# A change to a kernel

A Trainium2 kernel in raw Bass for eight cores. Each change is traced through the code before it is run; then its result is given, and at the end why.

## The inputs

From the reference program:

~~~python
kernel_name = 'mk_audio_tower_d1_tok_audfeat1024_r4_edd173'
~~~

The reference program's inputs, by name, type and shape, before any split over the cores:

~~~text
x: float32 [128, 250, 256]
L0_tok_w: float32 [256, 256]
L0_attn_time_maa_x: float32 [256]
L0_attn_time_maa_wkvrg: float32 [5, 256]
L0_attn_tm_w1: float32 [256, 160]
L0_attn_tm_w2: float32 [5, 32, 256]
L0_attn_time_decay: float32 [256]
L0_attn_td_w1: float32 [256, 64]
L0_attn_td_w2: float32 [64, 256]
L0_attn_time_faaaa: float32 [16, 16]
L0_attn_Wr: float32 [256, 256]
L0_attn_Wk: float32 [256, 256]
L0_attn_Wv: float32 [256, 256]
L0_attn_Wg: float32 [256, 256]
L0_attn_Wo: float32 [256, 256]
L0_attn_ln_w: float32 [256]
L0_attn_ln_b: float32 [256]
L0_ffn_combine_weights: float32 [2048, 8]
L0_ffn_top_idx: int32 [512, 8]
L0_ffn_W1: float32 [8, 256, 1024]
L0_ffn_b1: float32 [8, 1024]
L0_ffn_W2: float32 [8, 1024, 256]
L0_ffn_b2: float32 [8, 256]
~~~

## The kernel

This version passes the check below. Parts that the changes do not touch are left out, as marked.

~~~python
from contextlib import ExitStack
import concourse.bass as bass
from concourse import mybir
F32 = mybir.dt.float32
I32 = mybir.dt.int32
BF16 = mybir.dt.bfloat16
ALU = mybir.AluOpType
ACT = mybir.ActivationFunctionType
AX_X = mybir.AxisListType.X
P = 128
C = 256
NC = C // P
T = 125
B = 128
NCORES = 8
BL = B // NCORES
EPS = 1e-5
SIZES = (4, 4, 4, 4)
NG = len(SIZES)
assert sum(SIZES) == BL
STARTS = tuple(sum(SIZES[:g]) * T for g in range(NG))
GB = max(SIZES)
GT = GB * T
K = 16
HEADS = P // K
LORA = 32
NMIX = 5
DW = 64
UNITS = NC * K
BATCH = 4
BATCHES = UNITS // BATCH
QUAD = 32
VREP_RING, KV_RING, RING, RS_RING = 4, 3, 4, 10
PADS, MADE = 3, 6
E, CAP, FF, NTOK = 8, 512, 1024, 2048
NF = FF // P
TPE = CAP // P
NQ = E * NF
HID_RING, H_BANKS = 4, 2
EARLY = 5
MOE = "moe"
MSEQ = -(-NTOK // T)
MFULL = MSEQ // NCORES
MT = MFULL * T + NTOK - (MSEQ - 1) * T
MTILES = -(-MT // P)
PLACES = 104
PASSES = -(-MT // PLACES)
assert PLACES <= P
assert MSEQ == NCORES * MFULL + 1 and MT <= STARTS[NG - 2]
COL = {"maa_x": 0, "maa": NC, "decay": NC * 6, "u": NC * 7, "ln_w": NC * 8, "ln_b": NC * 9}
NPAR = NC * 10
AHEAD_SLOT = {"tok0": 17, "tok1": 18, "mean": 21, "var": 25}
AHEAD_STEP = {"diff": 10, "gate": 20, "cent": 23, "xn": 28, "sx": 28, "xxx": 30}
SOONER = {1: 8}
FRONT_SLOT = {"m": 0, "m4": 1, "td": 6, "ww0": 8, "ww1": 8, "k0": 10, "k1": 11, "v0": 13, "v1": 14, "r0": 15, "r1": 16,
              "g0": 22, "g1": 23,
              **{f"delta{f}{c}": (3, 5, 7, 9, 12)[f] for f in range(NMIX) for c in range(NC)}}
RUK_SLOT = {"ruk0": 24, "ruk1": 26}
SCAN_SLOT = {"var0": 27}
TAIL_SLOT = {"var1": 9, "out0": 18, "out1": 20}
TAKE_0, TAKE_1 = 23, 7
YLAG = 5
FRONT_BANKS, TAIL_BANKS = 5, 1
NORM_WALK, FIRST_STEP_WALK, STEP_LAG = NG, NG + 1, -2
NORM_SLOT = {"mean": 2, "var": 7, "turn0": 14, "turn1": 15, "turn2": 16}
GATHER_AT, TAKE_STEP, SCATTER_AT, LISTS_STEP = 1, 2, 4, 1
MATCH_STEP = 5
LAYER_LAG = 2
STEPS, STEP_SLOTS = 1, 1
def walks():
    def at(g):
        return g if 0 <= g < NG else None
    return [(at(s + 1), at(s), at(s - 1), at(s - 2)) for s in range(-1, NG + 3)]
def steps_of(n, u):
    at = (n - FIRST_STEP_WALK) * UNITS + u - STEP_LAG
    return [q for q in range(at * STEPS // STEP_SLOTS, (at + 1) * STEPS // STEP_SLOTS) if 0 <= q < NQ]
def ahead_at(step, g):
    return (AHEAD_SLOT | AHEAD_STEP)[step] - SOONER.get(g, 0)
def pe_uses(kind):
    uses = []
    for n, (ahead, front, scan, tail) in enumerate(walks()):
# ... lines 82 to 101 left out
FRONT_TURN = {(use, g): n for n, (_, _, use, g) in enumerate(pe_uses("front"))}
TAIL_TURN = {(use, g): n for n, (_, _, use, g) in enumerate(pe_uses("tail"))}
def value_of(u):
    return u % BATCH * (K // BATCH) + u % K // BATCH
def lora_rows(f):
    first = f * LORA if f < NMIX - 1 else (f - 1) * LORA
    return slice(first, first + LORA)
def wait(eng, sem, value):
    if value > 0:
        eng.wait_ge(sem, value)
def tower(nc, d):
    with ExitStack() as ctx:
        def sb(name, shape, dt=F32):
            return ctx.enter_context(nc.sbuf_tensor(name, shape, dt))
        def ps(name):
            return ctx.enter_context(nc.psum_tensor(name, [P, 512], F32))
        def sem(name):
            return ctx.enter_context(nc.semaphore(name))
# ... lines 120 to 123 left out
        td_w2 = sb("td_w2", [P, C])
        head_u = sb("head_u", [P, NC, P])
        head_mean = sb("head_mean", [P, P])
        head_to_value = sb("head_to_value", [P, P])
        value_sum = sb("value_sum", [P, K // BATCH, QUAD])
# ... lines 129 to 133 left out
        def ahead_part(first, chunks):
            return ahead_buf[:, first * GT:(first + chunks) * GT].rearrange("p (c n) -> p c n", n=GT)
# ... lines 136 to 146 left out
        x_f = sb("x_f", [P, NMIX, NC, GT])
        rk = m_buf[:, 0:NC * GT].rearrange("p (c n) -> p c n", n=GT)
        w_s = sb("w_s", [P, 2, NC, GB, T])
        k_s = sb("k_s", [P, 2, NC, GT])
        r_s = sb("r_s", [P, 2, NC, GB, T])
        v_f = sb("v_f", [P, 2, NC, GT])
        gate = sb("gate", [P, 2, NC, GT])
        y_now = sb("y_now", [P, 2, NC, GT])
        vrep = sb("vrep", [P, VREP_RING, GT])
        kv = sb("kv", [P, KV_RING, GT])
        state = sb("state", [P, RING, GT + 1])
        rs = sb("rs", [P, RS_RING, GT])
        y = sb("y", [P, 2, NC, GT])
        y_sq = sb("y_sq", [P, NC, GT])
        params = sb("params", [P, NPAR])
        ident = sb("ident", [P, P])
        slots = sb("slots", [P, P])
        slot_col = sb("slot_col", [P, 1])
# ... lines 165 to 169 left out
        row_of = sb("row_of", [P, E, E], BF16)
        pos8 = sb("pos8", [E, MT])
        scale8 = sb("scale8", [E, MT])
        pos_t = sb("pos_t", [P, MTILES, E])
        most8 = sb("most8", [E, 1])
        most = sb("most", [1, 1])
# ... lines 176 to 178 left out
        same = flat_f[:, 0:E * TPE * MT // 2].bitcast(BF16).rearrange("p (t n) -> p t n", n=MT)
# ... lines 180 to 190 left out
        o_rows = m_buf[:, 2 * C:4 * C].rearrange("p (s n) -> p s n", s=2)
        pick = sx[:].rearrange("p c n -> p (c n)")[:, 0:2 * MTILES * PLACES] \
            .rearrange("p (s j n) -> p s j n", s=2, j=MTILES)
        spread = xn[:].rearrange("p c b t -> p (c b t)")[:, 0:2 * MT].rearrange("p (s n) -> p s n", s=2)
        front_bank = [ps(f"front{n}") for n in range(FRONT_BANKS)]
        tail_bank = [ps(f"tail{n}") for n in range(TAIL_BANKS)]
        y_ps = [ps(f"y_ps{n}") for n in range(NC)]
        h_banks, o_bank, sum_banks = front_bank[0:H_BANKS], front_bank[2], front_bank[3:5]
        params_ready = sem("params_ready")
        lists_ready = sem("lists_ready")
        biases_ready = sem("biases_ready")
        picks_made = sem("picks_made")
        same_ready = sem("same_ready")
# ... lines 204 to 206 left out
        turned = sem("turned")
        turned_read = sem("turned_read")
# ... lines 209 to 247 left out
        xf_ready = sem("xf_ready")
        xw_ready = sem("xw_ready")
        decay_ready = sem("decay_ready")
        r_copied = sem("r_copied")
        vrep_loaded = [sem(f"vrep_loaded{n}") for n in range(VREP_RING)]
        kv_ready = sem("kv_ready")
        scanned = sem("scanned")
        rs_ready = sem("rs_ready")
        y_part = sem("y_part")
        y_read = sem("y_read")
        y_squared = sem("y_squared")
        yrstd_ready = sem("yrstd_ready")
        yn_ready = sem("yn_ready")
# ... lines 261 to 265 left out
        def place(use, g):
            if (use, g) in FRONT_TURN:
                turn, n = divmod(FRONT_TURN[use, g], FRONT_BANKS)
                return front_bank[n], turn, front_filled[n], front_read[n]
            turn, n = divmod(TAIL_TURN[use, g], TAIL_BANKS)
            return tail_bank[n], turn, tail_filled[n], tail_read[n]
        def bank_of(use, g):
            return place(use, g)[0]
        def read_sem(use, g):
            return place(use, g)[3]
        def free(eng, use, g):
            _, turn, _, read = place(use, g)
            wait(eng, read, turn)
        def filled(eng, use, g):
            _, turn, fill, _ = place(use, g)
            wait(eng, fill, turn + 1)
        def was_read(eng, use, g):
            _, turn, _, read = place(use, g)
            wait(eng, read, turn + 1)
        def cols(g):
            return MT if g == MOE else SIZES[g] * T
        def by_seq(ap):
            return ap.rearrange("p (b t) -> p b t", t=T)
        def moe_cols(g):
            return min(max(MT - STARTS[g], 0), cols(g))
        def stores(count):
            return sum(moe_cols(g) < cols(g) for g in range(max(count, 0)))
        w1_dram = d["W1"].rearrange("e (c p) f -> e p c f", p=P)
        w2_dram = d["W2"].rearrange("e (n p) c -> e p n c", p=P)
        def rows_of(j):
            return min(P, MT - j * P)
        def load_w1(eng, e):
            eng.dma_start(w1[:, e % 2], w1_dram[e % E]).then_inc(w_loaded[e % 2], 16)
        def load_w2(eng, e):
            eng.dma_start(w2[:, e % 2], w2_dram[e % E]).then_inc(w_loaded[e % 2], 16)
        def load_lists(eng, e):
            for wide, source in ((scale_wide, scale8), (pos_wide, pos8)):
                eng.dma_start(wide[:, e % 2, :],
                              source[e % E:e % E + 1, :].unsqueeze(1).to_broadcast([1, P, MT])) \
                    .then_inc(lists_wide[e % 2], 16)
        def if_overflow(engine):
            engine.wait_ge(flag_ready, 1)
            return engine.If(engine.value_load(overflow[0:1, 0:1], min_val=0, max_val=1) > 0)
        block = ctx.enter_context(nc.Block())
        def each_slot(eng_slot):
            for n, stages in enumerate(walks()):
                for u in range(UNITS):
                    eng_slot(n, u, *stages)
        def load_x(eng, g):
            eng.dma_start(x_in[:, :, 0:cols(g)], x_dram[:, :, STARTS[g]:STARTS[g] + cols(g)]).then_inc(x_loaded, 16)
        def load_square(eng, tile, name, done):
            eng.dma_start(tile[:], d[name].rearrange("(c p) n -> p c n", p=P)).then_inc(done, 16)
        SMALL = 1 + NMIX + 2 + 4
        def make_diff(engine, g):
            engine.tensor_tensor(diff[:, :, 0:cols(g)], x_in[:, 0:NC, 0:cols(g)], x_in[:, NC:2 * NC, 0:cols(g)],
                                 ALU.subtract).then_inc(diff_ready, 1)
        def make_sx(engine, g):
            for c in range(NC):
                last = engine.tensor_tensor(by_seq(sx[:, c, 0:cols(g)]), xn[:, c, 0:SIZES[g], 0:T],
                                            xn[:, c, 0:SIZES[g], 1:T + 1], ALU.subtract)
            last.then_inc(sx_ready, 1)
        @block.sync
        def _(sp):
# ... lines 329 to 331 left out
            sp.dma_start(own_w, d["own_w"]).then_inc(lists_ready, 16)
            sp.dma_start(ident[:], d["ident"]).then_inc(lists_ready, 16)
            load_square(sp, tm_w1, "tm_w1", small_ready)
            sp.wait_ge(zeroed, PADS)
            for f in range(NMIX):
                sp.dma_start(tm_w2[lora_rows(f), f, :], d["tm_w2"][f * LORA:(f + 1) * LORA, :]).then_inc(small_ready, 16)
            sp.dma_start(td_w1[:, :, 0:DW], d["td_w1"].rearrange("(c p) n -> p c n", p=P)).then_inc(small_ready, 16)
            sp.dma_start(td_w2[0:DW, :], d["td_w2"]).then_inc(small_ready, 16)
            load_square(sp, w_k, "Wk", big_ready)
            load_square(sp, w_r, "Wr", big_ready)
            sp.dma_start(slots[:], d["slots"]).then_inc(biases_ready, 16)
            sp.dma_start(slot_col[:], d["slot_col"]).then_inc(biases_ready, 16)
            sp.dma_start(b1[:], d["b1"].rearrange("p (e n) -> p e n", e=E)).then_inc(biases_ready, 16)
            sp.dma_start(b2[:], d["b2"]).then_inc(biases_ready, 16)
            def spread_values(u, g):
                c, v = u // K, value_of(u)
                if u == 0:
                    was_read(sp, "v0", g)
                    was_read(sp, "v1", g)
                wait(sp, kv_ready, g * UNITS + u - VREP_RING + 1)
                rows = v_f[v * HEADS:(v + 1) * HEADS, g % 2, c, 0:cols(g)]
                sp.dma_start(vrep[:, u % VREP_RING, 0:cols(g)], rows.unsqueeze(1).to_broadcast([HEADS, K, cols(g)])) \
                    .then_inc(vrep_loaded[u % VREP_RING], 16)
            def slot(n, u, ahead, front, scan, tail):
                if scan is not None:
                    spread_values(u, scan)
                if n == NORM_WALK and u == 8:
                    sp.wait_ge(xn_ready, NG)
                    sp.wait_ge(res_ready, NG)
                    filled(sp, "m4", NG - 1)
                    for e in range(2):
                        load_w2(sp, e)
                if n == NORM_WALK:
                    for e, use in enumerate(("r1", "g1")):
                        if u == FRONT_SLOT[use] + 3:
                            filled(sp, use, NG - 1)
                            load_w1(sp, e)
                if n == NORM_WALK and u == FRONT_SLOT["g1"] + 4:
                    sp.wait_ge(pos_ready, 1)
                    sp.wait_ge(moe_xn_ready, 1)
                    for e in range(2):
                        load_lists(sp, e)
                for q in steps_of(n, u):
                    e, step = divmod(q, NF)
                    if step == LISTS_STEP and 1 <= e < E - 1:
                        sp.wait_ge(spread_made, e)
                        load_lists(sp, e + 1)
            each_slot(slot)
            sp.wait_ge(moe_summed, NC)
            sp.dma_start(out_dram[:, :, 0:MT], h_moe[:]).then_inc(moe_stored, 16)
            sp.wait_ge(moe_stored, 16)
        @block.tensor
        def _(pe):
            pe.wait_ge(made, MADE)
            pe.wait_ge(tok_ready, 16)
            def dense(use, g, weights, moving):
                bank, _, fill, _ = place(use, g)
                free(pe, use, g)
                for i in range(NC):
                    last = nc.tensor.matmul(bank[:, 0:cols(g)], weights(i), moving(i)[:, 0:cols(g)],
                                            start=(i == 0), stop=(i == NC - 1))
                last.then_inc(fill, 1)
            def single(use, g, weights, moving):
                bank, _, fill, _ = place(use, g)
                free(pe, use, g)
                nc.tensor.matmul(bank[:, 0:cols(g)], weights, moving[:, 0:cols(g)], start=True, stop=True) \
                    .then_inc(fill, 1)
            def choose_rows():
                pe.wait_ge(picks_made, E + 1)
                for t in range(E * TPE):
                    if t % TPE == 0:
                        pe.wait_ge(same_ready, t // TPE + 1)
                    last = nc.tensor.matmul(y_ps[0][0:E, 0:MT], row_of[:, t // TPE, :], same[:, t, :],
                                            start=(t == 0), stop=(t == E * TPE - 1))
                last.then_inc(counted, 1)
            def turn_places():
                pe.wait_ge(pos_ready, 1)
                for j in range(MTILES):
                    rows = slice(j * P, j * P + rows_of(j))
                    nc.tensor.transpose(y_ps[1][0:rows_of(j), j * E:(j + 1) * E], pos8[:, rows], ident[0:E, 0:E])
                at = MTILES * E
                nc.tensor.transpose(y_ps[1][0:1, at:at + E], most8[:], ident[0:E, 0:E]).then_inc(turned, 1)
            def norm_use(use, g):
                bank, _, fill, _ = place(use, g)
                if use == "mean":
                    for group in range(NG):
                        if moe_cols(group):
                            was_read(pe, "out0", group)
                            was_read(pe, "out1", group)
                    dense(use, g, lambda i: mean_w[:], lambda i: h_moe[:, i, :])
                elif use == "var":
                    pe.wait_ge(moe_squared, 1)
                    dense(use, g, lambda i: mean_w[:], lambda i: moe_sq[:, i, :])
                else:
                    j = int(use[-1])
                    pe.wait_ge(moe_xn_ready, 1)
                    free(pe, use, g)
                    for i in range(NC):
                        last = nc.tensor.transpose(bank[0:rows_of(j), i * P:(i + 1) * P],
                                                   moe_xn[:, i, j * P:j * P + rows_of(j)], ident[:])
                    last.then_inc(fill, 1)
            def gather(e):
                pe.wait_ge(pick_ready, e + 1)
                if e == 0:
                    for j in range(MTILES):
                        was_read(pe, f"turn{j}", MOE)
                bank, _, fill, _ = place(f"gather{e}", MOE)
                free(pe, f"gather{e}", MOE)
                for i in range(NC):
                    for j in range(MTILES):
                        last = nc.tensor.matmul(bank[:, i * PLACES:(i + 1) * PLACES], x_rows[:, j, i * P:(i + 1) * P],
                                                pick[:, e % 2, j, :], start=(j == 0), stop=(j == MTILES - 1))
                last.then_inc(fill, 1)
            def first_layer(q):
                e, n = divmod(q, NF)
                if n == 0:
                    pe.wait_ge(w_loaded[e % 2], 32 * (e // 2 + 1))
                    was_read(pe, f"gather{e}", MOE)
                wait(pe, hid_ready, q - H_BANKS + 1)
                for i in range(NC):
                    last = nc.tensor.matmul(h_banks[q % H_BANKS][:, 0:PLACES], w1[:, e % 2, i, n * P:(n + 1) * P],
                                            x_got[:, e % 2, i * PLACES:(i + 1) * PLACES],
                                            start=(i == 0), stop=(i == NC - 1))
                last.then_inc(h_filled, 1)
            def second_layer(q):
                e, n = divmod(q, NF)
                pe.wait_ge(hid_ready, q + 1)
                if n == 0:
                    wait(pe, o_ready, e)
                nc.tensor.matmul(o_bank[0:PLACES, 0:C], hid[:, q % HID_RING, :], w2[:, e % 2, n, :],
                                 start=(n == 0), stop=(n == NF - 1)).then_inc(hid_used, 1)
            def scatter(e):
                if e == 0:
                    pe.wait_ge(biases_ready, 16 * 4)
                    for c in range(NC):
                        nc.tensor.matmul(sum_banks[c][:, 0:MT], b2[:, c * P:(c + 1) * P], scale8[:], start=True,
                                         stop=False, skip_group_check=True)
                pe.wait_ge(o_ready, e + 1)
                pe.wait_ge(spread_made, e + 1)
                for c in range(NC):
                    last = nc.tensor.matmul(sum_banks[c][:, 0:MT], o_rows[:, e % 2, c * P:(c + 1) * P],
                                            spread[:, e % 2, :], start=False, stop=True, skip_group_check=True)
                last.then_inc(scattered, 1)
            def expert_step(q):
                e, n = divmod(q, NF)
                if q == 0:
                    gather(0)
                first_layer(q)
                if n == GATHER_AT and e + 1 < E:
                    gather(e + 1)
                if q >= LAYER_LAG:
                    second_layer(q - LAYER_LAG)
                if n == SCATTER_AT and e > 0:
                    scatter(e - 1)
                if q == NQ - 1:
                    for late in range(NQ - LAYER_LAG, NQ):
                        second_layer(late)
                    scatter(e)
# ... lines 490 to 525 left out
            def tail_use(use, g):
                c = int(use[-1])
                if use in ("ruk0", "ruk1"):
                    was_read(pe, f"r{c}", g)
                    single(use, g, head_u[:, c, :], rk[:, c, :])
                elif use in ("var0", "var1"):
                    wait(pe, y_squared, g * NC + c + 1)
                    single(use, g, head_mean[:], y_sq[:, c, :])
                else:
                    wait(pe, z_ready, g * NC + NC)
                    dense(use, g, lambda i: w_o[:, i, c * P:(c + 1) * P], lambda i: y[:, g % 2, i, :])
            def sum_keys(b, g):
                c, j = divmod(b, K // BATCH)
                wait(pe, rs_ready, g * UNITS + (b + 1) * BATCH)
                if j == 0:
                    wait(pe, y_read, g * NC + c - 1)
                for q in range(BATCH):
                    u = b * BATCH + q
                    last = nc.tensor.matmul(y_ps[c][q * QUAD:(q + 1) * QUAD, 0:cols(g)], value_sum[:, j, :],
                                            rs[:, (g * UNITS + u) % RS_RING, 0:cols(g)], start=(j == 0),
                                            stop=(j == K // BATCH - 1))
                last.then_inc(y_part, 1)
            uses = [(n, slot, use, g, kind, f) for kind, f in (("front", front_use), ("tail", tail_use))
                    for n, slot, use, g in pe_uses(kind)]
            def slot(n, u, ahead, front, scan, tail):
                if n == 0 and u == AHEAD_SLOT["var"] + 1:
                    choose_rows()
                if n == 1 and u == FRONT_SLOT["m4"] + 1:
                    turn_places()
                b, off = divmod(u - YLAG, BATCH)
                if off == BATCH - 1:
                    if b >= 0 and scan is not None:
                        sum_keys(b, scan)
                    if b < 0 and tail is not None:
                        sum_keys(BATCHES + b, tail)
                for walk, at, use, g, kind, emit in uses:
                    if (walk, at) == (n, u):
                        if g != MOE:
                            emit(use, g)
                        elif kind == "front":
                            norm_use(use, g)
                for q in steps_of(n, u):
                    expert_step(q)
# ... lines 569 to 579 left out
        def _(dve):
            nc.vector.memset(tm_w2[:], 0.0).then_inc(zeroed, 1)
            nc.vector.memset(td_w1[:], 0.0).then_inc(zeroed, 1)
            nc.vector.memset(td_w2[:], 0.0).then_inc(zeroed, 1)
            nc.vector.memset(mean_w[:], 1.0 / C).then_inc(made, 1)
            nc.vector.memset(eps4[:], 4 * EPS).then_inc(made, 1)
# ... lines 586 to 590 left out
            def set_up():
# ... lines 592 to 597 left out
                by_head = w_v[:].rearrange("p i (o v h) -> p (i o) h v", o=NC, h=HEADS)
                nc.vector.tensor_reduce(w_v_sum[:], by_head, AX_X, ALU.add).then_inc(w_v_summed, 1)
                dve.wait_ge(w_v_summed, 1)
                for n in range(NC * NC):
# ... lines 602 to 605 left out
            def compare_lists(first, last_expert):
                if first == 0:
                    dve.wait_ge(lists_ready, 16 * 4)
                    nc.vector.tensor_copy(idx_f[:], idx[:]).then_inc(count_step, 1)
                    dve.wait_ge(count_step, 1)
                for t in range(first * TPE, last_expert * TPE):
                    last = nc.vector.tensor_scalar(same[:, t, :], ids, idx_f[:, t:t + 1], None, ALU.is_equal)
                    if t % TPE == TPE - 1:
                        last.then_inc(same_ready, 1)
            def place_rows():
                dve.wait_ge(counted, 1)
                count = y_ps[0][0:E, 0:MT]
                nc.vector.memset(ones8, 1.0).then_inc(count_step, 1)
                nc.vector.tensor_tensor(scale8[:], count, own_w, ALU.mult).then_inc(count_step, 1)
                nc.vector.tensor_scalar(present, count, 1.0, None, ALU.min).then_inc(count_step, 1)
                dve.wait_ge(count_step, 4)
                nc.vector.tensor_tensor_scan(places, ones8, present, 0.0, ALU.mult, ALU.add).then_inc(count_step, 1)
                dve.wait_ge(count_step, 5)
                nc.vector.tensor_tensor(places, places, present, ALU.mult).then_inc(count_step, 1)
                dve.wait_ge(count_step, 6)
                nc.vector.tensor_reduce(most8[:], places, AX_X, ALU.max)
                nc.vector.tensor_scalar(pos8[:], places, -1.0, None, ALU.add).then_inc(pos_ready, 1)
            def take_places():
                nc.vector.memset(pos_t[:], -1.0).then_inc(turned_read, 1)
                dve.wait_ge(turned, 1)
                dve.wait_ge(turned_read, 1)
                for j in range(MTILES):
                    rows = rows_of(j)
                    nc.vector.tensor_copy(pos_t[0:rows, j, :], y_ps[1][0:rows, j * E:(j + 1) * E])
                at = MTILES * E
                nc.vector.tensor_reduce(most[:], y_ps[1][0:1, at:at + E], AX_X, ALU.max).then_inc(turned_read, 1)
                dve.wait_ge(turned_read, 2)
                nc.vector.tensor_scalar(overflow[:], most[:], float(PLACES), None, ALU.is_gt).then_inc(flag_ready, 1)
            def make_pick(e):
                if e >= 2:
                    filled(dve, f"gather{e - 2}", MOE)
                for j in range(MTILES):
                    last = nc.vector.tensor_scalar(pick[:, e % 2, j, :], slots[:, 0:PLACES],
                                                   pos_t[:, j, e % E:e % E + 1], None,
                                                   ALU.is_equal)
                last.then_inc(pick_ready, 1)
            def make_spread(e):
                dve.wait_ge(lists_wide[e % 2], 32 * (e // 2 + 1))
                wait(dve, scattered, e - 1)
                nc.vector.scalar_tensor_tensor(spread[:, e % 2, :], pos_wide[:, e % 2, :], slot_col[:],
                                               scale_wide[:, e % 2, :], ALU.is_equal, ALU.mult) \
                    .then_inc(spread_made, 1)
            def expert_step(q):
                e, n = divmod(q, NF)
                if n == MATCH_STEP:
                    make_spread(e)
                    if e + 2 < E:
                        make_pick(e + 2)
            def multiply(u, g):
                c = u // K
                if u == 0:
                    was_read(dve, "k0", g)
                    was_read(dve, "k1", g)
                count = g * UNITS + u
                wait(dve, vrep_loaded[u % VREP_RING], 16 * (count // VREP_RING + 1))
                wait(dve, scanned, count - KV_RING + 1)
                nc.vector.tensor_tensor(kv[:, (g * UNITS + u) % KV_RING, 0:cols(g)], vrep[:, u % VREP_RING, 0:cols(g)],
                                        k_s[:, g % 2, c, 0:cols(g)], ALU.mult).then_inc(kv_ready, 1)
            def scan_unit(u, g):
                if u == 0:
                    wait(dve, decay_ready, g * NC + NC)
                wait(dve, kv_ready, g * UNITS + u + 1)
                wait(dve, rs_ready, g * UNITS + u + 1 - RING)
                w = w_s[:, g % 2, u // K, 0:SIZES[g]].rearrange("p b t -> p (b t)")
                nc.vector.tensor_tensor_scan(state[:, u % RING, 1:cols(g) + 1], w,
                                             kv[:, (g * UNITS + u) % KV_RING, 0:cols(g)],
                                             0.0, ALU.mult, ALU.add).then_inc(scanned, 1)
            def take_y(c, g):
                wait(dve, y_part, g * BATCHES + (c + 1) * (K // BATCH))
                if g > 1:
                    filled(dve, "out1", g - 2)
                nc.vector.tensor_tensor(y[:, g % 2, c, 0:cols(g)], y_ps[c][:, 0:cols(g)], y_now[:, g % 2, c, 0:cols(g)],
                                        ALU.add).then_inc(y_read, 1)
            def normalise(c, g):
                wait(dve, yrstd_ready, g * NC + c + 1)
                nc.vector.tensor_tensor(y[:, g % 2, c, 0:cols(g)], y[:, g % 2, c, 0:cols(g)], y_sq[:, c, 0:cols(g)],
                                        ALU.mult).then_inc(yn_ready, 1)
            def slot(n, u, ahead, front, scan, tail):
# ... lines 689 to 714 left out
                if n == FIRST_STEP_WALK and u == 0:
                    filled(dve, "ruk1", NG - 1)
                    nc.vector.memset(o_rows[P - QUAD:, :, :], 0.0).then_inc(outputs_padded, 1)
                for q in steps_of(n, u):
                    expert_step(q)
                if scan is not None:
                    multiply(u, scan)
                    if u >= 1:
                        scan_unit(u - 1, scan)
                if u == 0 and tail is not None:
                    scan_unit(UNITS - 1, tail)
                if scan is not None:
                    if u == TAKE_0:
                        take_y(0, scan)
                    if u == SCAN_SLOT["var0"] + 3:
                        normalise(0, scan)
                if tail is not None:
                    g = tail
                    if u == TAKE_1:
                        take_y(1, g)
# ... lines 735 to 757 left out
                if front is not None:
# ... lines 759 to 778 left out
                    for c in range(NC):
# ... lines 780 to 786 left out
                        if u == RUK_SLOT[f"ruk{c}"] + 1:
# ... lines 788 to 790 left out
                            nc.vector.tensor_tensor(y_now[:, g % 2, c, 0:cols(g)], bank_of(use, g)[:, 0:cols(g)],
                                                    v_f[:, g % 2, c, 0:cols(g)], ALU.mult).then_inc(read_sem(use, g), 1)
                if ahead is not None:
                    g = ahead
# ... lines 795 to 845 left out
        def _(pool):
            nc.gpsimd.memset(row_of[:], 0.0).then_inc(picks_made, 1)
            nc.gpsimd.memset(x_rows[:], 0.0).then_inc(rows_zeroed, 1)
            pool.wait_ge(picks_made, 1)
            for e in range(E):
                nc.gpsimd.memset(row_of[:, e, e:e + 1], 1.0).then_inc(picks_made, 1)
            pool.wait_ge(made, MADE)
            def read_state(u, g):
                wait(pool, scanned, g * UNITS + u + 1)
                if u == 0:
                    wait(pool, r_copied, g * NC + NC)
                wait(pool, y_part, (g * UNITS + u - RS_RING) // BATCH + 1)
                r = r_s[:, g % 2, u // K, 0:SIZES[g]].rearrange("p b t -> p (b t)")
                nc.gpsimd.tensor_tensor(rs[:, (g * UNITS + u) % RS_RING, 0:cols(g)], r,
                                        state[:, u % RING, 0:cols(g)], ALU.mult) \
                    .then_inc(rs_ready, 1)
            def slot(n, u, ahead, front, scan, tail):
                if scan is not None and u >= 2:
                    read_state(u - 2, scan)
                if u < 2 and tail is not None:
                    read_state(UNITS - 2 + u, tail)
                if ahead is not None:
                    g = ahead
                    if u == ahead_at("diff", g) and g > 0:
                        wait(pool, x_loaded, 16 * (g + 1))
                        wait(pool, h_ready, g)
                        make_diff(nc.gpsimd, g)
                    if u == ahead_at("sx", g) and g > 0:
                        wait(pool, xn_ready, g + 1)
                        make_sx(nc.gpsimd, g)
                if front is not None:
                    g = front
                    for f in range(1, NMIX):
                        if u == FRONT_SLOT[f"delta{f}0"] + 2:
                            was_read(pool, f"delta{f}0", g)
                            was_read(pool, f"delta{f}1", g)
                            for c in range(NC):
                                last = nc.gpsimd.tensor_tensor(by_seq(x_f[:, f, c, 0:cols(g)]),
                                                               by_seq(x_f[:, f, c, 0:cols(g)]),
                                                               xn[:, c, 0:SIZES[g], 1:T + 1], ALU.add)
                            last.then_inc(xf_ready, 1)
            each_slot(slot)
        @block.scalar
        def _(act):
            def tanh_tables():
                nc.scalar.preload_act_table_set("silu_and_others")
# ... lines 892 to 895 left out
            act.dma_start(head_mean[:], d["head_block"]).then_inc(small_ready, 16)
            act.dma_start(head_to_value[:], d["head_to_value"]).then_inc(small_ready, 16)
            act.dma_start(value_sum[:], d["value_sum"].rearrange("p (j m) -> p j m", m=QUAD)).then_inc(small_ready, 16)
            load_square(act, w_g, "Wg", big_ready)
            load_square(act, w_o, "Wo", big_ready)
            def exp_tables():
                nc.scalar.preload_act_table_set("natural_log_exp_and_others")
            act.wait_ge(made, MADE)
            def column(name, c):
                return params[:, COL[name] + c:COL[name] + c + 1]
            def inverse_root(out, use, g, eps, done, tables=False):
                if tables:
                    exp_tables()
                filled(act, use, g)
                nc.scalar.activation(out, bank_of(use, g)[:, 0:cols(g)], ACT.Ln, bias=eps[:]).then_inc(read_sem(use, g), 1)
                was_read(act, use, g)
                nc.scalar.activation(out, out, ACT.Exp, scale=-0.5).then_inc(done, 1)
            def square(c, g):
                wait(act, y_read, g * NC + c + 1)
                wait(act, yn_ready, (g - 1) * NC + c + 1)
                nc.scalar.activation(y_sq[:, c, 0:cols(g)], y[:, g % 2, c, 0:cols(g)], ACT.Square).then_inc(y_squared, 1)
            def take_rows(e):
                use = f"gather{e}"
                filled(act, use, MOE)
                if e >= 2:
                    act.wait_ge(h_filled, (e - 1) * NF)
                nc.scalar.copy(x_got[:, e % 2, :], bank_of(use, MOE)[:, 0:NC * PLACES]).then_inc(read_sem(use, MOE), 1)
            def take_outputs(e):
                act.wait_ge(hid_used, (e + 1) * NF)
                act.wait_ge(outputs_padded, 1)
                wait(act, scattered, e - 1)
                nc.scalar.copy(o_rows[0:PLACES, e % 2, :], o_bank[0:PLACES, 0:C]).then_inc(o_ready, 1)
            def gelu(q):
                e, n = divmod(q, NF)
                act.wait_ge(h_filled, q + 1)
                wait(act, hid_used, q - HID_RING + 1)
                nc.scalar.activation(hid[:, q % HID_RING, :], h_banks[q % H_BANKS][:, 0:PLACES], ACT.Gelu_apprx_tanh,
                                     bias=b1[:, e % E, n:n + 1]).then_inc(hid_ready, 1)
            def expert_step(q):
                e, n = divmod(q, NF)
                if q == 0:
                    act.wait_ge(biases_ready, 16 * 4)
                    take_rows(0)
                if n == TAKE_STEP and e > 0:
                    take_outputs(e - 1)
                gelu(q)
                if n == GATHER_AT + 1 and e + 1 < E:
                    take_rows(e + 1)
                if n == 0 and 0 < e < E - 1:
                    load_w1(act, e + 1)
                if n == TAKE_STEP and 0 < e < E - 1:
                    load_w2(act, e + 1)
                if q == NQ - 1:
                    take_outputs(e)
            def slot(n, u, ahead, front, scan, tail):
# ... lines 951 to 977 left out
                if tail is not None:
# ... lines 979 to 984 left out
                    for c in range(NC):
                        if u == (0, TAIL_SLOT["var1"] + 4)[c]:
                            wait(act, yn_ready, g * NC + c + 1)
                            nc.scalar.activation(y[:, g % 2, c, 0:cols(g)], y[:, g % 2, c, 0:cols(g)], ACT.Identity,
                                                 bias=column("ln_b", c), scale=column("ln_w", c)).then_inc(affine_ready, 1)
                    if u == TAIL_SLOT["out1"] + 3 and moe_cols(g) < cols(g):
                        was_read(act, "out0", g)
# ... lines 992 to 997 left out
                if front is not None:
# ... lines 999 to 1004 left out
                    if u == FRONT_SLOT["ww0"] + 1:
                        wait(act, scanned, (g - 1) * UNITS)
                        for c in range(NC):
                            use = f"ww{c}"
# ... lines 1009 to 1016 left out
                    for c in range(NC):
                        use = f"k{c}"
                        if u == FRONT_SLOT[use] + 1:
                            wait(act, kv_ready, (g - 1) * UNITS)
                            filled(act, use, g)
                            nc.scalar.copy(k_s[:, g % 2, c, 0:cols(g)], bank_of(use, g)[:, 0:cols(g)]) \
                                .then_inc(read_sem(use, g), 1)
                        use = f"v{c}"
                        if u == FRONT_SLOT[use] + 1:
                            filled(act, use, g)
                            nc.scalar.copy(v_f[:, g % 2, c, 0:cols(g)], bank_of(use, g)[:, 0:cols(g)]) \
                                .then_inc(read_sem(use, g), 1)
                        use = f"r{c}"
                        if u == FRONT_SLOT[use] + 1:
                            wait(act, rs_ready, (g - 1) * UNITS)
                            filled(act, use, g)
                            nc.scalar.copy(r_s[:, g % 2, c, 0:SIZES[g], 1:T],
                                           by_seq(bank_of(use, g)[:, 0:cols(g)])[:, :, 1:T]).then_inc(r_copied, 1)
                        use = f"g{c}"
# ... lines 1036 to 1074 left out
def core_sequences():
    rest = list(range(MSEQ, B))
    cores = []
    for j in range(NCORES):
        own = list(range(j * MFULL, (j + 1) * MFULL)) + ([MSEQ - 1] if j == 0 else [])
        cores.append(own + [rest.pop(0) for _ in range(BL - len(own))])
    return cores
def kernel(**inputs):
    import numpy as np
    import concourse.bacc as bacc
    from concourse.bass_utils import run_bass_kernel_spmd
    def get(name):
        return np.asarray(inputs[name])
    def columns(a):
        return a.reshape(-1, P).T
    attn = "L0_attn_"
    idx = get("L0_ffn_top_idx")
    if idx.dtype.itemsize == 8:
        idx = np.ascontiguousarray(idx).view(np.int32).reshape(CAP, E, 2)[:, :, 0]
    own = np.arange(P)
    by_value = np.arange(C).reshape(NC, HEADS, K).transpose(0, 2, 1).reshape(-1)
    shared = {
        "tok_w": get("L0_tok_w"), "Wr": get(attn + "Wr"), "Wk": get(attn + "Wk"), "Wv": get(attn + "Wv")[:, by_value],
        "Wg": get(attn + "Wg")[:, by_value], "Wo": get(attn + "Wo")[by_value], "tm_w1": get(attn + "tm_w1"),
        "tm_w2": get(attn + "tm_w2").reshape(NMIX * LORA, C), "td_w1": get(attn + "td_w1"),
        "td_w2": get(attn + "td_w2"),
        "params": np.concatenate([columns(get(attn + n)) for n in
                                  ("time_maa_x", "time_maa_wkvrg", "time_decay", "time_faaaa")]
                                 + [columns(get(attn + n)[by_value]) for n in ("ln_w", "ln_b")], 1),
        "head_block": (own[:, None] % HEADS == own % HEADS).astype(np.float32),
        "head_to_value": (own[:, None] // K == own % HEADS).astype(np.float32),
        "value_sum": (np.arange(QUAD) == np.arange(K // BATCH)[:, None] * HEADS + (own // K)[:, None, None])
        .astype(np.float32).reshape(P, -1),
        "idx": idx.reshape(TPE, P, E).transpose(1, 2, 0).reshape(P, E * TPE),
        "ident": np.eye(P, dtype=np.float32),
        "slots": np.ascontiguousarray(np.broadcast_to(own.astype(np.float32), (P, P))),
        "slot_col": own.astype(np.float32)[:, None],
        "b1": get("L0_ffn_b1").reshape(E, NF, P).transpose(2, 0, 1).reshape(P, E * NF),
        "b2": get("L0_ffn_b2"),
        "W1": get("L0_ffn_W1"), "W2": get("L0_ffn_W2"),
    }
    shared = {"in_" + name: np.ascontiguousarray(a) for name, a in shared.items()}
# ... lines 1117 to 1119 left out
    for seqs in cores:
# ... lines 1121 to 1124 left out
        in_maps.append({
            **shared,
            "in_x": np.ascontiguousarray(x[seqs].reshape(BL * T, 2, C).transpose(1, 2, 0)),
            "in_own_w": own_w,
            "in_ids": np.ascontiguousarray(np.broadcast_to(np.where(mine, tokens, -1).astype(np.float32), (P, MT))),
        })
    nc = bacc.Bacc("TRN2", target_bir_lowering=False, num_devices=1)
    d = {name[3:]: nc.dram_tensor(name, a.shape, mybir.dt.from_np(a.dtype), kind="ExternalInput").ap()
         for name, a in in_maps[0].items()}
    d["out"] = nc.dram_tensor("out", (C, BL * T), F32, kind="ExternalOutput").ap()
    tower(nc, d)
    r = run_bass_kernel_spmd(nc, in_maps, core_ids=list(range(NCORES)))
    out = np.empty((B, T, C), np.float32)
    for seqs, result in zip(cores, r.results):
        out[seqs] = result["out"].T.reshape(BL, T, C)
    return out
~~~

## The check

Each version is built for the chip and then run in the instruction-level simulator with its race detector on. The run must end, and the outputs must be finite and agree with the reference within bounds. A version can fail by a data race, a semaphore race, a deadlock, NaN or inf, wrong values, a read of memory that it has not written, or a refusal by the build. The simulator fills memory that was never written with NaN and refuses most reads of bytes that still belong to an earlier tile.

## Change 1, to the kernel above

~~~diff
--- before.py
+++ after.py
@@ -30,7 +30,7 @@
 BATCH = 4
 BATCHES = UNITS // BATCH
 QUAD = 32
-VREP_RING, KV_RING, RING, RS_RING = 4, 3, 4, 10
+VREP_RING, RING, RS_RING = 4, 4, 10
 PADS, MADE = 3, 6
 E, CAP, FF, NTOK = 8, 512, 1024, 2048
 NF = FF // P
@@ -153,7 +153,6 @@
         gate = sb("gate", [P, 2, NC, GT])
         y_now = sb("y_now", [P, 2, NC, GT])
         vrep = sb("vrep", [P, VREP_RING, GT])
-        kv = sb("kv", [P, KV_RING, GT])
         state = sb("state", [P, RING, GT + 1])
         rs = sb("rs", [P, RS_RING, GT])
         y = sb("y", [P, 2, NC, GT])
@@ -194,7 +193,8 @@
         spread = xn[:].rearrange("p c b t -> p (c b t)")[:, 0:2 * MT].rearrange("p (s n) -> p s n", s=2)
         front_bank = [ps(f"front{n}") for n in range(FRONT_BANKS)]
         tail_bank = [ps(f"tail{n}") for n in range(TAIL_BANKS)]
-        y_ps = [ps(f"y_ps{n}") for n in range(NC)]
+        y_ps = ps("y_ps")
+        kv = ps("kv")
         h_banks, o_bank, sum_banks = front_bank[0:H_BANKS], front_bank[2], front_bank[3:5]
         params_ready = sem("params_ready")
         lists_ready = sem("lists_ready")
@@ -251,6 +251,7 @@
         r_copied = sem("r_copied")
         vrep_loaded = [sem(f"vrep_loaded{n}") for n in range(VREP_RING)]
         kv_ready = sem("kv_ready")
+        v_stored = [sem(f"v_stored{c}") for c in range(NC)]
         scanned = sem("scanned")
         rs_ready = sem("rs_ready")
         y_part = sem("y_part")
@@ -345,12 +346,11 @@
             sp.dma_start(b2[:], d["b2"]).then_inc(biases_ready, 16)
             def spread_values(u, g):
                 c, v = u // K, value_of(u)
-                if u == 0:
-                    was_read(sp, "v0", g)
-                    was_read(sp, "v1", g)
+                if u % K == 0:
+                    sp.wait_ge(v_stored[c], 16 * (g + 1))
                 wait(sp, kv_ready, g * UNITS + u - VREP_RING + 1)
-                rows = v_f[v * HEADS:(v + 1) * HEADS, g % 2, c, 0:cols(g)]
-                sp.dma_start(vrep[:, u % VREP_RING, 0:cols(g)], rows.unsqueeze(1).to_broadcast([HEADS, K, cols(g)])) \
+                rows = d["v_rows"][g % 2, c, v * HEADS:(v + 1) * HEADS, 0:cols(g)]
+                sp.dma_start(vrep[:, u % VREP_RING, 0:cols(g)], rows.unsqueeze(0).to_broadcast([K, HEADS, cols(g)])) \
                     .then_inc(vrep_loaded[u % VREP_RING], 16)
             def slot(n, u, ahead, front, scan, tail):
                 if scan is not None:
@@ -401,16 +401,16 @@
                 for t in range(E * TPE):
                     if t % TPE == 0:
                         pe.wait_ge(same_ready, t // TPE + 1)
-                    last = nc.tensor.matmul(y_ps[0][0:E, 0:MT], row_of[:, t // TPE, :], same[:, t, :],
+                    last = nc.tensor.matmul(y_ps[0:E, 0:MT], row_of[:, t // TPE, :], same[:, t, :],
                                             start=(t == 0), stop=(t == E * TPE - 1))
                 last.then_inc(counted, 1)
             def turn_places():
                 pe.wait_ge(pos_ready, 1)
                 for j in range(MTILES):
                     rows = slice(j * P, j * P + rows_of(j))
-                    nc.tensor.transpose(y_ps[1][0:rows_of(j), j * E:(j + 1) * E], pos8[:, rows], ident[0:E, 0:E])
+                    nc.tensor.transpose(y_ps[0:rows_of(j), j * E:(j + 1) * E], pos8[:, rows], ident[0:E, 0:E])
                 at = MTILES * E
-                nc.tensor.transpose(y_ps[1][0:1, at:at + E], most8[:], ident[0:E, 0:E]).then_inc(turned, 1)
+                nc.tensor.transpose(y_ps[0:1, at:at + E], most8[:], ident[0:E, 0:E]).then_inc(turned, 1)
             def norm_use(use, g):
                 bank, _, fill, _ = place(use, g)
                 if use == "mean":
@@ -538,10 +538,10 @@
                 c, j = divmod(b, K // BATCH)
                 wait(pe, rs_ready, g * UNITS + (b + 1) * BATCH)
                 if j == 0:
-                    wait(pe, y_read, g * NC + c - 1)
+                    wait(pe, y_read, g * NC + c)
                 for q in range(BATCH):
                     u = b * BATCH + q
-                    last = nc.tensor.matmul(y_ps[c][q * QUAD:(q + 1) * QUAD, 0:cols(g)], value_sum[:, j, :],
+                    last = nc.tensor.matmul(y_ps[q * QUAD:(q + 1) * QUAD, 0:cols(g)], value_sum[:, j, :],
                                             rs[:, (g * UNITS + u) % RS_RING, 0:cols(g)], start=(j == 0),
                                             stop=(j == K // BATCH - 1))
                 last.then_inc(y_part, 1)
@@ -614,7 +614,7 @@
                         last.then_inc(same_ready, 1)
             def place_rows():
                 dve.wait_ge(counted, 1)
-                count = y_ps[0][0:E, 0:MT]
+                count = y_ps[0:E, 0:MT]
                 nc.vector.memset(ones8, 1.0).then_inc(count_step, 1)
                 nc.vector.tensor_tensor(scale8[:], count, own_w, ALU.mult).then_inc(count_step, 1)
                 nc.vector.tensor_scalar(present, count, 1.0, None, ALU.min).then_inc(count_step, 1)
@@ -631,9 +631,9 @@
                 dve.wait_ge(turned_read, 1)
                 for j in range(MTILES):
                     rows = rows_of(j)
-                    nc.vector.tensor_copy(pos_t[0:rows, j, :], y_ps[1][0:rows, j * E:(j + 1) * E])
+                    nc.vector.tensor_copy(pos_t[0:rows, j, :], y_ps[0:rows, j * E:(j + 1) * E])
                 at = MTILES * E
-                nc.vector.tensor_reduce(most[:], y_ps[1][0:1, at:at + E], AX_X, ALU.max).then_inc(turned_read, 1)
+                nc.vector.tensor_reduce(most[:], y_ps[0:1, at:at + E], AX_X, ALU.max).then_inc(turned_read, 1)
                 dve.wait_ge(turned_read, 2)
                 nc.vector.tensor_scalar(overflow[:], most[:], float(PLACES), None, ALU.is_gt).then_inc(flag_ready, 1)
             def make_pick(e):
@@ -663,8 +663,8 @@
                     was_read(dve, "k1", g)
                 count = g * UNITS + u
                 wait(dve, vrep_loaded[u % VREP_RING], 16 * (count // VREP_RING + 1))
-                wait(dve, scanned, count - KV_RING + 1)
-                nc.vector.tensor_tensor(kv[:, (g * UNITS + u) % KV_RING, 0:cols(g)], vrep[:, u % VREP_RING, 0:cols(g)],
+                wait(dve, scanned, count)
+                nc.vector.tensor_tensor(kv[:, 0:cols(g)], vrep[:, u % VREP_RING, 0:cols(g)],
                                         k_s[:, g % 2, c, 0:cols(g)], ALU.mult).then_inc(kv_ready, 1)
             def scan_unit(u, g):
                 if u == 0:
@@ -673,13 +673,13 @@
                 wait(dve, rs_ready, g * UNITS + u + 1 - RING)
                 w = w_s[:, g % 2, u // K, 0:SIZES[g]].rearrange("p b t -> p (b t)")
                 nc.vector.tensor_tensor_scan(state[:, u % RING, 1:cols(g) + 1], w,
-                                             kv[:, (g * UNITS + u) % KV_RING, 0:cols(g)],
+                                             kv[:, 0:cols(g)],
                                              0.0, ALU.mult, ALU.add).then_inc(scanned, 1)
             def take_y(c, g):
                 wait(dve, y_part, g * BATCHES + (c + 1) * (K // BATCH))
                 if g > 1:
                     filled(dve, "out1", g - 2)
-                nc.vector.tensor_tensor(y[:, g % 2, c, 0:cols(g)], y_ps[c][:, 0:cols(g)], y_now[:, g % 2, c, 0:cols(g)],
+                nc.vector.tensor_tensor(y[:, g % 2, c, 0:cols(g)], y_ps[:, 0:cols(g)], y_now[:, g % 2, c, 0:cols(g)],
                                         ALU.add).then_inc(y_read, 1)
             def normalise(c, g):
                 wait(dve, yrstd_ready, g * NC + c + 1)
@@ -719,10 +719,7 @@
                     expert_step(q)
                 if scan is not None:
                     multiply(u, scan)
-                    if u >= 1:
-                        scan_unit(u - 1, scan)
-                if u == 0 and tail is not None:
-                    scan_unit(UNITS - 1, tail)
+                    scan_unit(u, scan)
                 if scan is not None:
                     if u == TAKE_0:
                         take_y(0, scan)
@@ -1026,6 +1023,10 @@
                             filled(act, use, g)
                             nc.scalar.copy(v_f[:, g % 2, c, 0:cols(g)], bank_of(use, g)[:, 0:cols(g)]) \
                                 .then_inc(read_sem(use, g), 1)
+                            wait(act, kv_ready, (g - 1) * UNITS)
+                            was_read(act, use, g)
+                            act.dma_start(d["v_rows"][g % 2, c, :, 0:cols(g)], v_f[:, g % 2, c, 0:cols(g)]) \
+                                .then_inc(v_stored[c], 16)
                         use = f"r{c}"
                         if u == FRONT_SLOT[use] + 1:
                             wait(act, rs_ready, (g - 1) * UNITS)
@@ -1094,16 +1095,17 @@
     own = np.arange(P)
     by_value = np.arange(C).reshape(NC, HEADS, K).transpose(0, 2, 1).reshape(-1)
     shared = {
-        "tok_w": get("L0_tok_w"), "Wr": get(attn + "Wr"), "Wk": get(attn + "Wk"), "Wv": get(attn + "Wv")[:, by_value],
+        "tok_w": get("L0_tok_w"), "Wr": get(attn + "Wr")[:, by_value], "Wk": get(attn + "Wk")[:, by_value], "Wv": get(attn + "Wv")[:, by_value],
         "Wg": get(attn + "Wg")[:, by_value], "Wo": get(attn + "Wo")[by_value], "tm_w1": get(attn + "tm_w1"),
         "tm_w2": get(attn + "tm_w2").reshape(NMIX * LORA, C), "td_w1": get(attn + "td_w1"),
-        "td_w2": get(attn + "td_w2"),
+        "td_w2": get(attn + "td_w2")[:, by_value],
         "params": np.concatenate([columns(get(attn + n)) for n in
-                                  ("time_maa_x", "time_maa_wkvrg", "time_decay", "time_faaaa")]
-                                 + [columns(get(attn + n)[by_value]) for n in ("ln_w", "ln_b")], 1),
+                                  ("time_maa_x", "time_maa_wkvrg")]
+                                 + [columns(get(attn + n).reshape(-1)[by_value]) for n in
+                                    ("time_decay", "time_faaaa", "ln_w", "ln_b")], 1),
         "head_block": (own[:, None] % HEADS == own % HEADS).astype(np.float32),
-        "head_to_value": (own[:, None] // K == own % HEADS).astype(np.float32),
-        "value_sum": (np.arange(QUAD) == np.arange(K // BATCH)[:, None] * HEADS + (own // K)[:, None, None])
+        "head_to_value": (own[:, None] % HEADS == own % HEADS).astype(np.float32),
+        "value_sum": (np.arange(QUAD) == np.arange(K // BATCH)[:, None] * HEADS + (own % HEADS)[:, None, None])
         .astype(np.float32).reshape(P, -1),
         "idx": idx.reshape(TPE, P, E).transpose(1, 2, 0).reshape(P, E * TPE),
         "ident": np.eye(P, dtype=np.float32),
@@ -1131,6 +1133,7 @@
     nc = bacc.Bacc("TRN2", target_bir_lowering=False, num_devices=1)
     d = {name[3:]: nc.dram_tensor(name, a.shape, mybir.dt.from_np(a.dtype), kind="ExternalInput").ap()
          for name, a in in_maps[0].items()}
+    d["v_rows"] = nc.dram_tensor("v_rows", (2, NC, P, GT), F32, kind="Internal").ap()
     d["out"] = nc.dram_tensor("out", (C, BL * T), F32, kind="ExternalOutput").ap()
     tower(nc, d)
     r = run_bass_kernel_spmd(nc, in_maps, core_ids=list(range(NCORES)))
~~~

### Trace

1. Hunks in order.
 - Constants: KV_RING is removed; the SBUF `kv` ring goes.
 - PSUM: `y_ps` becomes one bank and `kv` becomes one bank.
 - Semaphores: `v_stored[0..1]` are added.
 - `spread_values`: waits on `v_stored[c]` at u%16==0 and reads DRAM `v_rows` as [K, HEADS, cols].
 - `choose_rows`, `turn_places`, `place_rows`, `take_places`: use the single `y_ps`.
 - `sum_keys`: waits `y_read` g*NC+c instead of one less.
 - `multiply`: waits `scanned` ≥ count and writes PSUM `kv`; `scan_unit` reads it; `take_y` reads the single bank.
 - DVE slot: `scan_unit(u)` directly follows `multiply(u)`; the tail scan of unit 31 goes.
 - ACT: after each v copy, a store to `v_rows`.
 - Host: Wr, Wk, td_w2, decay and u are permuted; `head_to_value` and `value_sum` use own % HEADS; `v_rows` is declared.

2. PSUM space: 5 front + 1 tail + 1 `y_ps` + 1 `kv` = 8 banks, all of PSUM. 500 fp32 columns are 2000 bytes, inside one 2 KiB bank. SBUF shrinks.

3. Are the `kv` operands legal? `multiply` has two SBUF inputs and an fp32 PSUM output. The scan has w in SBUF and `kv` in PSUM, so one PSUM tensor input, which the Trainium skill's PSUM page permits for VectorE. Only DVE touches that bank. Unit 0: multiply waits scanned 0, kv_ready becomes 1, the scan waits 1, scanned becomes 1. Unit 17 of g=1: multiply waits scanned 49, the scan waits kv_ready 50. Unit 31 of g=3: 127, then 128. Both the write-read and read-write pairs are closed by waits.

4. Does moving the scan earlier stall the ring? `scan_unit(23, g)` needs rs_ready 32g+20, so pool unit 19, whose wait is y_part 8g+(19-10)//4+1 = 8g+3, batches 0 to 2. PE emits batch 2 at u=16. No cycle. For unit 31, rs_ready 32g+28 needs pool unit 27 and y_part 8g+5, batch 4, emitted at PE u=24.

5. Can one `y_ps` hold both chunks? PE emits batch 3 at u=20; DVE takes chunk 0 at u=23 after y_part 8g+4; PE batch 4 at u=24 waits y_read 2g+1, which that take gives. Batch 7 is emitted at u=4 of the next walk; `take_y(1,g)` runs at u=7 with y_part 8g+8 and makes y_read 2g+2; batch 0 of g+1 at u=8 waits exactly 2(g+1). Before that read at DVE u=7, the scan of unit 7 needs only pool unit 3, whose y_part requirement is 8(g+1)-1, met by PE at u=0. The bank alternates correctly.

6. The MoE counts share this bank. The transposes wait `pos_ready`, which follows the `count_step` waits that cover both reads of `count`. `take_places` waits `turned`. The first `sum_keys` is at walk 2, u=8, and needs rs_ready 4, so scanned 4 from DVE. The slot in which DVE calls `take_places` is left out; if it precedes the walk-2 scans, its own wait of turned_read 2 closes this. Nothing printed contradicts it.

7. Layout. `by_value` puts key k of head h at partition 8k+h. The source [K, HEADS, cols] fills partition 8k+h with row v*8+h. `value_sum` and `head_to_value` use own % 8, the head in that layout. Rk, kk, decay and u are permuted alike, and the outputs remain in value order v*8+h. The tm_w1 and maa columns act on model channels and stay. The sums are consistent.

8. `v_rows` data: ACT copies into `v_f`, waits `was_read`, which that copy increments, and then stores. SP reads after `v_stored[c]`. Overwriting half g%2 waits kv_ready 32(g-1), which covers every multiply of g-2, each after its vrep load had landed. Overwriting `v_f` at g is after the k0 wait of the same value; those multiplies imply both chunks' stores for g-2 had landed. The WAR pairs close.

9. Is each `v_stored[c]` wait met only by its own store? Chunk 0: the store of g+1 is issued at ACT slot 14 of the walk in which g is scanned. It follows `filled("v0", g+1)`; PE emits v0 at slot 13, after `sum_keys(0,g)` at u=8, which needs rs_ready 32g+4. That needs scans, vrep loads and hence SP's wait of 16(g+1) on `v_stored[0]`. Ordered.

10. Chunk 1: SP waits `v_stored[1]` ≥ 16(g+1) only at u=16 of scan g. ACT issues the chunk-1 store of g+1 at slot 15 of the same walk, after `filled("v1", g+1)`, PE slot 14. By slot 14 PE has emitted only batches 0 and 1 (u=8, u=12), which imply units up to 7, all chunk 0. The explicit wait kv_ready 32g covers groups up to g-1 only. The pool additions feeding that v1 are also at early slots, after reads of units below 16. No printed wait makes ACT at slot 15 depend on SP at u=16.

11. Numbers for g=0: store(0, chunk 1) is issued in walk 1, slot 15; store(1, chunk 1) in walk 2, slot 15, with kv_ready 32g' = 0 for g'=g=0, so no wait. SP in walk 2 at u=16 wants 16. Nothing has established that the first store landed, and both add to `v_stored[1]`. The Trainium skill's DMA page states that two DMAs in flight sharing a semaphore can let the earlier wait pass by the later one's early engine completions; the same queue does not cure it. SP may then load vrep for unit 16 from rows not fully landed. In simulated time the first store would have a whole walk to land, so values would likely be right; the ordering is still missing.

12. Do left-out ACT lines close it? Parts of the ACT slot are hidden; a wait on unit 16 or later before slot 15 would close it, but DVE reaches multiply(16) only in its slot 16. No printed line does so.

13. Weighing: banks, layout, kv alternation and the `y_ps` handoff hold as far as printed. The one fault found is the chunk-1 store semaphore, whose increments from successive groups are not ordered with SP's wait at u=16. The forecast is a semaphore race report, with a pass possible if the detector accepts the same-queue order.

Verdict before the run: it fails with a semaphore race (chance of passing: 32 in 100).

### Result

The version failed with a semaphore race.

~~~text
SemaphoreRace: Activation (I-4343) increments semaphore 169:v_stored1 from 16 to 32 and is not ordered after SP (I-102)'s wait for it >= 16, which can be met by Activation (I-4296) (incremented it to 16) and also by this update: on hardware the wait may pass after either.
~~~

## Trying a fix

Steps 10 and 11 found this fault: Activation's I-4343 is the chunk-1 store of g=1, taking v_stored1 from 16 to 32, I-4296 that of g=0, and SP's I-102 the wait for 16 at `u % K == 0`. A repair must put that wait before something the later store follows.

~~~diff
--- before.py
+++ after.py
@@ -347,6 +347,7 @@
             def spread_values(u, g):
                 c, v = u // K, value_of(u)
-                if u % K == 0:
-                    sp.wait_ge(v_stored[c], 16 * (g + 1))
+                if u == 0:
+                    for stored in v_stored:
+                        sp.wait_ge(stored, 16 * (g + 1))
                 wait(sp, kv_ready, g * UNITS + u - VREP_RING + 1)
                 rows = d["v_rows"][g % 2, c, v * HEADS:(v + 1) * HEADS, 0:cols(g)]
~~~

At u=0 SP waits for both stores before any vrep load of group g. The next group's stores follow v0 and v1 on PE, hence batch 0 of g, its scans and those loads, so both increments come after the waits. No semaphore is added. Both stores are issued in the preceding walk, so no cycle is seen. The remaining risk is a second fault in left-out lines, such as the shared `y_ps` handoff or the permuted layout. Chance of passing: 83 in 100.

The patched version passed the check.

The pass confirms that the chunk-1 race is gone and that the check finds no second fault behind it; the patched version was not run on a chip. The patch cures the fault. It gives up the change's separate chunk-1 wait, so the loads of units 0 to 15 also wait for that store. "A repair must put that wait before something the later store follows" is too strong: with one semaphore per chunk and per `g % 2` the wait could stay at `u % K == 0`. An ACT wait for the previous group's store before the next one would do as well, since an increment ordered after those that a wait counted is safe too.

## Why change 1 failed

The deciding rule is the message's, and the Trainium skill's DMA page gives the same one: two DMAs in flight on one semaphore can together meet the earlier wait. Before the change SP read `v_f` directly after `was_read` on v0 and v1, so no store completion was counted. By that page a chip could read rows not yet landed, though the first store has about a walk to land.

The trace in hindsight. The forecast was right. Steps 10 and 11 decided it.

Step 8's reason fails for chunk 1: "those multiplies imply both chunks' stores for g-2 had landed". In the failing version the wait for 16(g-1) on `v_stored[1]` can be met partly by the store of g-1, so by these waits only chunk 0 is implied.

Steps 6 and 12 rested on left-out slot lines. The result settles step 12: no hidden line orders the pair. The patched version's pass finds no fault in the bank sharing of steps 5 and 6 or the layout of step 7, which it keeps. It also relies, now for both chunks, on the chain that step 9 traced from SP's wait at u = 0.

To carry over. When a DRAM bounce buffer is double-buffered but its store semaphore is shared by all groups, check for each chunk that the next group's store is ordered after the reader's wait, or after the completion of the store that this wait counts. A wait placed at mid-walk can lack the chain that protects the one at its start.
